# A change to a kernel

A Trainium2 kernel in raw Bass. Each change is traced through the code before it is run; then its result is given, and at the end why.

## The inputs

The reference program's inputs, by name, type and shape:

~~~text
x: float32 [4, 512, 512]
ctx_2048: float32 [4, 64, 512]
mask_BxS2_ik0: int32 [4, 64]
g_xattn: float32 [1]
g_ffn: float32 [1]
L0_xattn_Wq: float32 [512, 512]
L0_xattn_bq: float32 [512]
L0_xattn_Wk: float32 [512, 512]
L0_xattn_bk: float32 [512]
L0_xattn_Wv: float32 [512, 512]
L0_xattn_bv: float32 [512]
L0_xattn_Wo: float32 [512, 512]
L0_xattn_bo: float32 [512]
L0_xattn_ln_gamma: float32 [512]
L0_xattn_ln_beta: float32 [512]
L0_xattn_residual_scale: float32 []
L0_ffn_gate_weight: float32 [8, 512]
L0_ffn_gate_up_proj: float32 [8, 2048, 512]
L0_ffn_down_proj: float32 [8, 512, 1024]
~~~

## The kernel

This version passes the check below. Parts that the changes do not touch are left out, as marked.

~~~python
import concourse.bass as bass
from concourse import mybir
from contextlib import ExitStack
ALU = mybir.AluOpType
ACT = mybir.ActivationFunctionType
AX = mybir.AxisListType
F32 = mybir.dt.float32
F32R = mybir.dt.float32r
I32 = mybir.dt.int32
F16 = mybir.dt.float16
P = 128
H = 512
KC = H // P
NB = 4
S = 512
TT = S // P
NT = NB * TT
TOK = NB * S
T = 64
# ... lines 20 to 22 left out
E = 8
I = 1024
# ... lines 25 to 31 left out
SLOTT = MAXT + 3
# ... lines 33 to 38 left out
RING = 4
def flamingo_gated_block(nc, x, ctx_t, consts, w_attn, b_rows, w_exp, out):
    st = ExitStack()
    with st:
        def sb(name, shape, dt=F32, scope=st):
            return scope.enter_context(nc.sbuf_tensor(name, shape, dt))
        def sem(name):
            return st.enter_context(nc.semaphore(name))
        bank = [st.enter_context(nc.psum_tensor(f"bank{i}", [P, 512], F32)) for i in range(8)]
# ... lines 48 to 53 left out
        ident = sb("ident", [P, P])
        logits = sb("logits", [P, NT, E])
# ... lines 56 to 59 left out
        gate_w = cst[:, NB + 2 * KC + 3:NB + 2 * KC + 3 + KC * E].rearrange("p (k e) -> p k e", k=KC)
# ... lines 61 to 85 left out
        dh = sb("dh", [P, TT, H], F32, pa)
        xr = sb("xr", [P, TT, H], F32, pa)
# ... lines 88 to 101 left out
        ht = sb("ht", [P, 2, KC, P], F32, pa)
# ... lines 103 to 136 left out
        rsh = sb("rsh", [P, TT], F32, pa)
# ... lines 138 to 192 left out
        wload = [sem(f"attn_weights{w}_loaded") for w in range(4)]
        cload, xload, rload, crload, setup = (sem(n) for n in
            ("constants_loaded", "x_loaded", "residual_loaded", "context_loaded", "pool_setup"))
        gates_ready, w_hi_done, w_lo_done = sem("gates_ready"), sem("attn_w_hi"), sem("attn_w_lo")
        dset, row_load = sem("vector_setup"), sem("bias_rows_loaded")
        wk_load = [sem(f"key_weight_chunk{k}_loaded") for k in range(1, KC)]
        wk_h, wk_l = sem("key_weight_hi"), sem("key_weight_lo")
        wv_load = [sem(f"value_weight_chunk{k}_loaded") for k in range(1, KC)]
        wv_h, wv_l = sem("value_weight_hi"), sem("value_weight_lo")
        ln_bias, ln_stats, ln_mean, ln_var, ln_rstd, hs_done = (sem(n) for n in
            ("ln_bias", "ln_stats", "ln_mean", "ln_var", "ln_rstd", "hs_done"))
        xt_tr, xt_h, xt_l = sem("xt_transposed"), sem("xt_hi_done"), sem("xt_lo_done")
        c_h, c_l, kv_mm, kv_sb, k_h, k_l, v_h, v_l = (sem(n) for n in
            ("context_hi", "context_lo", "kv_product", "kv_biased", "k_hi_placed", "k_lo_placed",
             "v_hi_placed", "v_lo_placed"))
        q_mm, q_h, q_l = sem("q_product"), sem("q_hi_done"), sem("q_lo_done")
        s_mm, s_clip, s_exp, e_h, e_l = (sem(n) for n in
            ("scores_product", "scores_clipped", "exp_done", "exp_hi_done", "exp_lo_done"))
        pair_mm, o_ev, den_c, den_r, r_h, r_l, r_mm, o_nd, o_h, o_l = (sem(n) for n in
            ("pair_product", "context_copied", "sums_copied", "sums_inverted", "inverse_hi", "inverse_lo",
             "inverse_spread", "context_normalised", "o_hi_done", "o_lo_done"))
        o_l2, last_xb = sem("o_lo_second_half_done"), sem("last_x_with_beta")
        d_mm, dstats, dmean, dvar, drstd, dgam, xb_done, x1_done = (sem(n) for n in
            ("delta_product", "delta_stats", "delta_mean", "delta_var", "delta_rstd",
             "delta_gamma", "x_with_beta", "x1_done"))
        hstats, hmean, hvar, hrstd, hbias, h_done = (sem(n) for n in
            ("h_stats", "h_mean", "h_var", "h_rstd", "h_bias", "h_done"))
        bo_done = sem("delta_bias_split")
        h_tr, h_ev, lg_mm, lg_done = (sem(n) for n in ("h_transposed", "h_evacuated", "logits_product", "logits_done"))
# ... lines 222 to 227 stand in the diff
        w_next, w_moved = sem("slot_weights_taken"), sem("slot_weights_moved")
        tables = sem("tables_ready")
        raw_in = [sem(f"raw_piece{p}_loaded") for p in range(GU + DH)]
        gu_hi, gu_split, dn_h, dn_split = (sem(n) for n in ("gu_hi_done", "gu_split_done", "down_hi_done", "down_split_done"))
        idx_g, idx_s, gath, scat = (sem(n) for n in ("gather_index", "scatter_index", "rows_gathered", "rows_scattered"))
        gt_tr, gt_h, gt_l = sem("slot_rows_transposed"), sem("slot_rows_hi"), sem("slot_rows_lo")
        gu_mm, silu_done, hid_done, hd_tr, hd_h, hd_l = (sem(n) for n in
            ("gate_up_product", "silu_done", "hidden_done", "hidden_transposed", "hidden_hi", "hidden_lo"))
        y_mm, y_ready, y_free = sem("down_product"), sem("y_ready"), sem("y_added")
        block = st.enter_context(nc.Block())
        def product3(eng, psum, a_hi, a_lo, b_hi, b_lo, n=KC, first=True, last=True):
            for k in range(n):
                for j, (a, b) in enumerate(((a_hi, b_hi), (a_hi, b_lo), (a_lo, b_hi))):
                    mm = eng.matmul(psum, a(k), b(k), start=(first and k == 0 and j == 0),
                                    stop=(last and k == n - 1 and j == 2))
            return mm
        k_bank = (bank[0], bank[1], bank[6], bank[7])
        LAST = NB - 1
        tail_bank = (bank[4], bank[5], bank[6], bank[7])
        weight_halves = ((wk_hi[:, :, :], wk_lo[:, :, :]), (wv_hi[:, :, :], wv_lo[:, :, :]),
                         (wq_hi[:, :, :], wq_lo[:, :, :]), (wo_hi[:, :, :], wo_lo[:, :, :]))
        def h_bank(t, tail):
            return bank[t if tail else t % 2]
        def v_heads(n, q, g):
            v = v_all[g * T:g * T + T, bass.ds(n + 1 - g, 1), :].rearrange("p o (m a d) -> p (o m) a d", m=KC, a=4)
# ... lines 253 to 256 left out
        def _(sp):
            sp.dma_start(c_raw[:, :, :], ctx_t).then_inc(crload, 16)
            for k in range(KC):
                sp.dma_start(raw[:, 0, k * H:(k + 1) * H], w_attn[0][:, k * H:(k + 1) * H]).then_inc(
                    wk_load[k - 1] if k else wload[0], 16)
            for k in range(KC):
                sp.dma_start(raw[:, 1, k * H:(k + 1) * H], w_attn[1][:, k * H:(k + 1) * H]).then_inc(
                    wv_load[k - 1] if k else wload[1], 16)
            sp.dma_start(xs[:, :, :], x_b[0]).then_inc(xload, 16)
            sp.dma_start(raw[:, 2, :], w_attn[2]).then_inc(wload[2], 16)
            sp.dma_start(rows[:, :, :], b_rows.partition_broadcast(P)).then_inc(row_load, 16)
            sp.dma_start(raw[:, 3, :], w_attn[3]).then_inc(wload[3], 16)
            for t in range(TT):
                sp.sem_inc(x1_store[t], 16)
                sp.sem_inc(h_store[t], 16)
            def stores(n):
                for t in range(TT):
                    sp.wait_ge(x1_done, n * TT + t + 1)
                    sp.dma_start(out_rows[n * TT + t], xr[:, t, :]).then_inc(x1_store[t], 16)
                    sp.wait_ge(h_done, n * TT + t + 1)
                    sp.dma_start(h_rows[n * TT + t], dh[:, t, :]).then_inc(h_store[t], 16)
            def batch(b, back):
                sp.wait_ge(hs_done, b * TT + TT)
                sp.dma_start(xs[:, :, :], x_b[b + 1]).then_inc(xload, 16)
                if back:
# ... lines 282 to 288 stand in the diff
            with sp.Fori(1, LAST) as b:
                batch(b, True)
            stores(LAST - 1)
            sp.wait_ge(o_l, NT)
            sp.wait_ge(o_l2, KC)
            sp.wait_ge(e_l, NB * PAIRS)
            for p in range(2):
                sp.dma_start(raw[:, p, :], w_exp[0, p]).then_inc(raw_in[p], 16)
            sp.wait_ge(d_mm, NT)
            for p in range(2, GU):
                sp.dma_start(raw[:, p, :], w_exp[0, p]).then_inc(raw_in[p], 16)
            stores(LAST)
            for t in range(TT):
                sp.wait_ge(x1_store[t], 16 * (NB + 1))
                sp.wait_ge(h_store[t], 16 * (NB + 1))
            sp.wait_ge(lg_done, TT + NT)
            for p in range(GU, GU + DH):
                sp.dma_start(raw[:, p, :], w_exp[0, p]).then_inc(raw_in[p], 16)
            sp.wait_ge(cw_ready, 1)
            sp.dma_start(h_cw, cw[:, :, :]).then_inc(cw_store, 16)
            sp.wait_ge(gath, 16)
            with sp.Fori(1, E) as e:
                for p in range(GU):
                    sp.wait_ge(gu_split, (e - 1) * GU + p + 1)
                    sp.dma_start(raw[:, p, :], w_exp[e, p]).then_inc(raw_in[p], 16)
                for p in range(DH):
                    sp.wait_ge(dn_split, (e - 1) * DH + p + 1)
                    sp.dma_start(raw[:, GU + p, :], w_exp[e, GU + p]).then_inc(raw_in[GU + p], 16)
        @block.vector
        def _(dve):
            dve.sem_inc(hd_l, 2)
            dve.sem_inc(lg_done, TT)
            dve.wait_ge(crload, 16)
            dve.wait_ge(c_h, 1)
            dve.tensor_tensor(c_lo[:, :, :], c_raw[:, :, :], f32(c_hi[:, :, :]), ALU.subtract).then_inc(c_l, 1)
            def split_weight(w):
                hi, lo = (a.rearrange("p k n -> p (k n)") for a in weight_halves[w])
                dve.wait_ge(w_hi_done, w - 1)
                if w == 3:
                    dve.scalar_tensor_tensor(out=lo, in0=raw[:, w, :], scalar=tg[:, 2:3], in1=f32(hi),
                                             op0=ALU.mult, op1=ALU.subtract).then_inc(w_lo_done, 1)
                else:
                    dve.tensor_tensor(lo, raw[:, w, :], f32(hi), ALU.subtract).then_inc(w_lo_done, 1)
            def ln_statistics(n, tiles=range(TT)):
# ... lines 333 to 345 left out
                dve.tensor_scalar(mn_a[:, :], mv_a[:, :, 0], -1.0, None, ALU.mult)
                dve.tensor_scalar(ve_a[:, :], mv_a[:, :, 1], EPS, None, ALU.add).then_inc(ln_var, 1)
            def x_low(n, k, first=False):
                dve.wait_ge(xt_h, n * KC + k + 1)
                dve.tensor_tensor(xt_lo[:, k, :], (k_bank[k] if first else bank[k % 2])[:, :], f32(xt_hi[:, k, :]),
                                  ALU.subtract).then_inc(xt_l, 1)
            def q_low(n, m):
                dve.wait_ge(q_h, n * KC + m + 1)
                dve.scalar_tensor_tensor(out=q_lo[:, m, :], in0=bank[2 + m % 2][:, :], scalar=bcol[:, 0, m:m + 1],
                                         in1=f32(q_hi[:, m, :]), op0=ALU.add, op1=ALU.subtract).then_inc(q_l, 1)
            def k_low(n):
                for g in range(4):
# ... lines 358 to 360 left out
                    dve.tensor_tensor(kbd_lo[r, :, c], k_all[r, :, bass.ds(n * T, T)], f32(kbd_hi[r, :, c]),
                                      ALU.subtract).then_inc(k_l, 1)
            def v_low(n):
                for i in range(4):
# ... lines 365 to 367 left out
                    dve.tensor_tensor(vbd_lo[r, :, q, 2 * q + g, :], v_heads(n, q, g),
                                      f32(vbd_hi[r, :, q, 2 * q + g, :]), ALU.subtract).then_inc(v_l, 1)
            def invert_sums(n):
# ... lines 371 to 374 left out
                dve.tensor_scalar(r_two[0:LO_ROW + NH, :], rden[:, :], 1.0, None, ALU.mult).then_inc(r_h, 1)
                dve.wait_ge(r_h, n + 1)
                dve.tensor_tensor(r_two[2 * LO_ROW:3 * LO_ROW + NH, :], rden[:, :], f32(r_two[0:LO_ROW + NH, :]),
                                  ALU.subtract).then_inc(r_l, 1)
            def normalise(n, m):
                dve.wait_ge(r_mm, n * KC + m + 1)
                dve.wait_ge(o_ev, n * KC + m + 1)
                dve.tensor_tensor(o_un[:, m, :], bank[m % 2][:, :], o_un[:, m, :], ALU.mult).then_inc(o_nd, 1)
            def update_and_residual(n, u, r, last=False):
                delta = None if u is None else tail_bank[u] if last else bank[2 + u % 2]
                if r is not None:
                    dve.wait_ge(dgam, n * TT + r + 1)
                    dve.wait_ge(drstd, n * TT + r + 1)
# ... lines 388 to 393 stand in the diff
                                             in1=(xs if last else xr)[:, r, :],
                                             op0=ALU.mult, op1=ALU.add).then_inc(x1_done, 1)
                    dve.wait_ge(x1_done, n * TT + r + 1)
                    dve.bn_stats(st6h[:, r, :], xr[:, r, :]).then_inc(hstats, 1)
                if u is not None:
                    dve.wait_ge(d_mm, n * TT + u + 1)
# ... lines 400 to 405 left out
                    dve.wait_ge(hmean, n * TT + r + 1)
                    dve.tensor_scalar(veh[:, r:r + 1], mvh[:, r, 1:2], EPS, None, ALU.add).then_inc(hvar, 1)
                if u is not None:
                    plain(dve)
                    dve.wait_ge(dstats, n * TT + u + 1)
                    dve.bn_aggr(mv[:, u, :], st6[:, u, :]).then_inc(dmean, 1)
# ... lines 412 to 425 stand in the diff
                    dve.wait_ge(s_exp, b * PAIRS + s - 1)
                dve.tensor_scalar(sc[:, s % 2, :], bank[4 + s % 2][:, :], lim[:, bass.ds(b, 1)], -CLIP,
                                  ALU.min, ALU.max).then_inc(s_clip, 1)
            def scale_rows():
                dve.wait_ge(gates_ready, 1)
                dve.tensor_scalar(rows[:, 1, :], rows[:, 1, :], tg[:, 2:3], None, ALU.mult).then_inc(dset, 1)
                dve.tensor_scalar(rows[:, 2:4, :], rows[:, 2:4, :], tg[:, 0:1], None, ALU.mult).then_inc(dset, 1)
            def split_bias():
                dve.wait_ge(dset, 5)
                dve.wait_ge(setup, 22)
                dve.tensor_scalar(bo_two[0:1, :], rows[0:1, 1, :], 1.0, None, ALU.mult).then_inc(bo_done, 1)
                dve.tensor_scalar(bo_two[LO_ROW:LO_ROW + 1, :], rows[LO_ROW:LO_ROW + 1, 1, :], 1.0, None,
                                  ALU.mult).then_inc(bo_done, 1)
                dve.wait_ge(bo_done, 2)
                dve.tensor_tensor(bo_two[LO_ROW:LO_ROW + 1, :], rows[LO_ROW:LO_ROW + 1, 1, :],
                                  f32(bo_two[LO_ROW:LO_ROW + 1, :]), ALU.subtract).then_inc(bo_done, 1)
# ... lines 442 to 447 left out
            def batch(b, back):
                if back:
# ... lines 450 to 477 left out
                if back:
# ... lines 479 to 482 left out
                if not back:
# ... lines 484 to 493 left out
            for k in range(KC):
                dve.wait_ge(wk_h, k + 1)
                dve.tensor_tensor(wk_lo[:, k, :], raw[:, 0, k * H:(k + 1) * H], f32(wk_hi[:, k, :]),
                                  ALU.subtract).then_inc(wk_l, 1)
            for k in range(KC):
                dve.wait_ge(wv_h, k + 1)
                dve.tensor_tensor(wv_lo[:, k, :], raw[:, 1, k * H:(k + 1) * H], f32(wv_hi[:, k, :]),
                                  ALU.subtract).then_inc(wv_l, 1)
            ln_statistics(0)
            dve.wait_ge(kv_mm, 1)
            dve.wait_ge(cload, 16)
            for m in range(KC):
                kb = dve.tensor_scalar(k_all[:, m, :], k_bank[m][:, 0:NB * T], bcol[:, 1, m:m + 1], None, ALU.add)
                if m % 2 == 1:
                    kb.then_inc(kv_sb, 1)
            dve.tensor_scalar(tg[:, 2:3], gsc[:, 2:3], 0.0, 0.3, ALU.max, ALU.min).then_inc(dset, 1)
            dve.tensor_scalar(lim[:, :], mask_sb[:, :], 0.5, 2.0 * CLIP, ALU.is_gt, ALU.mult).then_inc(dset, 1)
            split_weight(2)
# ... lines 512 to 517 stand in the diff
            k_low(0)
            q_low(0, 0)
            dve.wait_ge(dset, 2)
            dve.tensor_scalar(lim[:, :], lim[:, :], -CLIP, None, ALU.add).then_inc(dset, 1)
            dve.wait_ge(dset, 3)
            q_low(0, 1)
            clip(0, 0, True)
# ... lines 525 to 527 left out
            def normalise_half(half, m):
# ... lines 529 to 532 left out
                dve.tensor_tensor(o_un[:, m, cols], tail_bank[m][:, cols], o_un[:, m, cols], ALU.mult).then_inc(o_nd, 1)
            def first_half_low(m):
                dve.wait_ge(o_h, LAST * KC + m + 1)
                dve.tensor_tensor(o_lo[:, m, 0:S // 2], o_un[:, m, 0:S // 2], f32(o_hi[:, m, 0:S // 2]),
                                  ALU.subtract).then_inc(o_l, 1)
# ... lines 538 to 557 left out
            for t in range(TT + 1):
                update_and_residual(LAST, t if t < TT else None, t - 1 if t > 0 else None, last=True)
            for t in range(TT):
                keep_logits(NB - 1, t)
            def split_lo(dst, hi, p, done):
                dve.tensor_tensor(dst.rearrange("p k n -> p (k n)"), raw[:, p, :],
                                  f32(hi.rearrange("p k n -> p (k n)")), ALU.subtract).then_inc(done, 1)
# ... lines 565 to 572 left out
            def bc(ap):
                return ap.to_broadcast(NE3)
            dve.wait_ge(rt_pool, 12)
            dve.wait_ge(lg_done, TT + NT)
            def bc(ap):
                return ap.to_broadcast(NE3)
# ... lines 579 to 633 left out
            link(dve.tensor_tensor(ind[:, :, :], iota_tile[:, :].unsqueeze(1).to_broadcast([P, E, SLOTT]),
                                   tend[:, :, :].to_broadcast([P, E, SLOTT]), ALU.is_ge))
            link(dve.tensor_reduce(tabf[:, :, 0], ind[:, 0:E - 1, :].rearrange("p e n -> p n e"), AX.X, ALU.add))
            link(dve.memset(tabf[:, :, 1:4], 0.0))
            link(dve.tensor_tensor(tabf[:, 0:SLOTT - 1, 1], tabf[:, 1:SLOTT, 0], tabf[:, 0:SLOTT - 1, 0], ALU.subtract))
# ... lines 639 to 645 left out
            dve.tensor_tensor(gt_lo[:, :, :].rearrange("p k n -> p (k n)"), bank[6][:, :],
                              f32(gt_hi[:, :, :].rearrange("p k n -> p (k n)")), ALU.subtract).then_inc(gt_l, 1)
# ... lines 648 to 651 left out
            with dve.Fori(0, used) as g:
                expert = dve.value_load(tile_tab[0:1, bass.ds(g, 1), 0:1].rearrange("p a b -> p (a b)"), min_val=0, max_val=E - 1)
                last = dve.value_load(tile_tab[0:1, bass.ds(g, 1), 1:2].rearrange("p a b -> p (a b)"), min_val=0, max_val=1)
                first = dve.value_load(tile_tab[0:1, bass.ds(g, 1), 2:3].rearrange("p a b -> p (a b)"), min_val=0, max_val=1)
                def hidden_lo(p):
                    dve.wait_ge(hd_h, g * GU + p + 1)
                    dve.tensor_tensor(hd_lo[:, 2 * p:2 * p + 2, :].rearrange("p k n -> p (k n)"),
                                      bank[4 + p % 2][:, 0:256],
                                      f32(hd_hi[:, 2 * p:2 * p + 2, :].rearrange("p k n -> p (k n)")),
                                      ALU.subtract).then_inc(hd_l, 1)
# ... lines 662 to 669 left out
                for p in range(GU):
                    dve.wait_ge(silu_done, g * GU + p + 1)
                    dve.tensor_tensor(hid[:, p, :], silu[:, p, :], bank[p][:, 256:512], ALU.mult).then_inc(hid_done, 1)
                    if p >= 2:
                        hidden_lo(p - 2)
                    if p < 2:
                        with dve.If(last):
# ... lines 677 to 683 left out
                dve.tensor_tensor(gt_lo[:, :, :].rearrange("p k n -> p (k n)"), bank[6][:, :],
                                  f32(gt_hi[:, :, :].rearrange("p k n -> p (k n)")), ALU.subtract).then_inc(gt_l, 1)
                with dve.If(last):
                    next_lo(2)
                    next_lo(3)
        @block.gpsimd
        def _(pool):
            pool.memset(ident[:, :], 0.0).then_inc(setup, 1)
            pool.wait_ge(setup, 1)
# ... lines 693 to 698 stand in the diff
            pool.memset(den[:, :], 1.0).then_inc(setup, 1)
            pool.wait_ge(setup, 14)
            for g in range(2):
                pool.memset(f32(hsel[g * T:g * T + T, NH - 2 + g:NH - 1 + g]), 1.0).then_inc(setup, 1)
            for i, row in enumerate((0, LO_ROW, 2 * LO_ROW, 3 * LO_ROW)):
                pool.wait_ge(setup, 16 + i)
# ... lines 705 to 711 left out
            def ln_inverse(n):
# ... lines 713 to 715 left out
                pool.tensor_tensor(nm_a[:, :], mn_a[:, :], rs_a[:, :], ALU.mult).then_inc(ln_bias, 1)
            def o_low(n, m):
                pool.wait_ge(o_h, n * KC + m + 1)
                pool.tensor_tensor(o_lo[:, m, :], o_un[:, m, :], f32(o_hi[:, m, :]), ALU.subtract).then_inc(o_l, 1)
            def add_beta(n, t):
                pool.wait_ge(rload, (n + 1) * 16)
                pool.tensor_tensor(xr[:, t, :], xr[:, t, :], rows[:, 3, :], ALU.add).then_inc(xb_done, 1)
# ... lines 723 to 725 left out
            def inverse_h(n, t):
                pool.wait_ge(hvar, n * TT + t + 1)
                pool.tensor_tensor(rsh[:, t:t + 1], veh[:, t:t + 1], mhalf[:, 0:1], ALU.pow).then_inc(hrstd, 1)
                plain(pool)
                pool.wait_ge(hrstd, n * TT + t + 1)
                pool.tensor_scalar(nmh[:, t:t + 1], mvh[:, t, 0:1], rsh[:, t:t + 1], -1.0,
                                   ALU.mult, ALU.mult).then_inc(hbias, 1)
            def ex_low(b, s):
                pool.wait_ge(e_h, b * PAIRS + s + 1)
                pool.tensor_tensor(ex_lo[:, s % RING, :], ex[:, s % 2, :], f32(ex_hi[:, s % RING, :]),
                                   ALU.subtract).then_inc(e_l, 1)
            def batch(b, back):
                if back:
# ... lines 739 to 811 left out
            for m in range(KC):
                pool.wait_ge(o_h, NT + m + 1)
                pool.tensor_tensor(o_lo[:, m, S // 2:S], o_un[:, m, S // 2:S], f32(o_hi[:, m, S // 2:S]),
                                   ALU.subtract).then_inc(o_l2, 1)
            inverse_delta(LAST - 1, 2)
            inverse_h(LAST - 1, 1)
            last_x_beta(0)
            inverse_delta(LAST - 1, 3)
            inverse_h(LAST - 1, 2)
            last_x_beta(1)
            inverse_h(LAST - 1, 3)
            for t in range(TT + 1):
# ... lines 824 to 829 stand in the diff
            pool.wait_ge(rt, weight_step[0])
            pool.tensor_tensor(w_oh[:, :, :, :], oh[:, :, :, :], wk[:, :, :].unsqueeze(3).to_broadcast(NE4),
                               ALU.mult).then_inc(rt_pool, 1)
            pool.wait_ge(rt_pool, 13)
            pool.tensor_tensor(cw[:, :, :], w_oh[:, 0, :, :], w_oh[:, 1, :, :], ALU.add).then_inc(cw_ready, 1)
            pool.wait_ge(rt, tile_step[0])
            for t in range(NT):
                pool.tensor_scalar(tok_tile[:, 1, t, :], iota_tile[:, :], tile_f[:, 1, t:t + 1], tok1[:, t:t + 1],
                                   ALU.is_equal, ALU.mult).then_inc(entry_tok, 1)
            pool.wait_ge(slots, 1)
            for t in range(TT):
                pool.wait_ge(h_store[t], 16 * (NB + 1))
            pool.wait_ge(cw_store, 16)
            pool.wait_ge(pad_store, 80)
            def gather(rows):
                pool.indirect_dma_start(out=xg[:, 0:HW], out_offset=None, in_=h_dram[:, :],
                                        in_offset=bass.IndirectOffsetOnAxis(ap=rows, axis=0)
# ... lines 847 to 857 left out
            with pool.Fori(0, used) as g:
# ... lines 859 to 862 left out
                pool.tensor_copy(g_idx[:, :], slot_idx[:, bass.ds(g + 2, 1)]).then_inc(idx_g, 1)
# ... lines 864 to 867 left out
                pool.tensor_copy(s_idx[:, :], slot_idx[:, bass.ds(g, 1)]).then_inc(idx_s, 1)
# ... lines 869 to 871 left out
                pool.indirect_dma_start(out=out[:, :],
                                        out_offset=bass.IndirectOffsetOnAxis(ap=s_idx[:, 0:1], axis=0),
# ... lines 874 to 878 left out
            for t in range(TT):
                pool.wait_ge(x1_store[t], 16 * (NB + 1))
        @block.scalar
        def _(act):
            act.sem_inc(y_free, 1)
            act.wait_ge(crload, 16)
            act.activation(c_hi[:, :, :], c_raw[:, :, :], ACT.Copy).then_inc(c_h, 1)
            def split_weight(w):
                act.wait_ge(wload[w], 16)
                hi = weight_halves[w][0].rearrange("p k n -> p (k n)")
                if w == 3:
                    act.wait_ge(dset, 1)
                    act.activation(hi, raw[:, w, :], ACT.Copy, scale=tg[:, 2:3]).then_inc(w_hi_done, 1)
                else:
                    act.activation(hi, raw[:, w, :], ACT.Copy).then_inc(w_hi_done, 1)
            def normalise_x(n, tiles=range(TT)):
                act.wait_ge(ln_bias, n + 1)
                for t in tiles:
                    act.activation(hs[:, t, :], xs[:, t, :], ACT.Identity, scale=rs_a[:, t:t + 1],
                                   bias=nm_a[:, t:t + 1]).then_inc(hs_done, 1)
            def x_high(n, chunks=range(KC), first=False):
                for k in chunks:
                    act.wait_ge(xt_tr, n * KC + k + 1)
                    act.activation(xt_hi[:, k, :], (k_bank[k] if first else bank[k % 2])[:, :], ACT.Copy).then_inc(xt_h, 1)
# ... lines 903 to 906 left out
            def k_high(n):
                for g in range(4):
                    r = slice(g * HD, g * HD + HD)
                    act.activation(kbd_hi[r, :, (g % 2) * T:(g % 2) * T + T], k_all[r, :, bass.ds(n * T, T)],
                                   ACT.Copy).then_inc(k_h, 1)
            def v_high(n):
                for i in range(4):
                    q, g = i // 2, i % 2
                    act.activation(vbd_hi[g * T:g * T + T, :, q, 2 * q + g, :], v_heads(n, q, g),
                                   ACT.Copy).then_inc(v_h, 1)
            def o_high(n, m):
                act.wait_ge(o_nd, n * KC + m + 1)
                act.activation(o_hi[:, m, :], o_un[:, m, :], ACT.Copy).then_inc(o_h, 1)
            def normalise_h(n, t):
                act.wait_ge(x1_done, n * TT + t + 1)
                act.wait_ge(hbias, n * TT + t + 1)
                act.activation(dh[:, t, :], xr[:, t, :], ACT.Identity, scale=rsh[:, t:t + 1],
                               bias=nmh[:, t:t + 1]).then_inc(h_done, 1)
            def h_copy(n, t, tail=False):
                act.wait_ge(h_tr, n * TT + t + 1)
                if tail and t >= 2:
                    act.wait_ge(lg_mm, n * TT + t - 1)
                act.activation(ht[:, t % 2, :, :].rearrange("p k n -> p (k n)"), h_bank(t, tail)[:, :],
# ... lines 930 to 937 stand in the diff
                    act.wait_ge(e_l, b * PAIRS + s - 1)
                act.activation(ex[:, s % 2, :], sc[:, s % 2, :], ACT.Exp, scale=INV_SCALE).then_inc(s_exp, 1)
                act.wait_ge(s_exp, b * PAIRS + s + 1)
                if not first:
                    act.wait_ge(pair_mm, b * PAIRS + s - RING + 1)
                act.activation(ex_hi[:, s % RING, :], ex[:, s % 2, :], ACT.Copy).then_inc(e_h, 1)
            def o_copy(b, m, back):
                act.wait_ge(pair_mm, b * PAIRS + 2 * m + 2)
                if back:
                    act.wait_ge(o_l, (b - 1) * KC + m + 1)
                act.activation(o_un[:, m, :], bank[6][:, :], ACT.Copy).then_inc(o_ev, 1)
            def copy_sums(b):
                act.wait_ge(pair_mm, b * PAIRS + PAIRS)
                for half in range(2):
                    dn = act.activation(den[half * LO_ROW:half * LO_ROW + NH, :],
                                        bank[7][0:NH, half * (S // 2):(half + 1) * (S // 2)], ACT.Copy, scale=1.0 + 1e-8)
                dn.then_inc(den_c, 1)
            def batch(b, back):
                def exps(s):
                    act.wait_ge(s_clip, b * PAIRS + s + 1)
                    act.wait_ge(e_l, b * PAIRS + s - 1)
                    act.activation(ex[:, s % 2, :], sc[:, s % 2, :], ACT.Exp, scale=INV_SCALE).then_inc(s_exp, 1)
# ... lines 960 to 962 left out
                    act.activation(ex_hi[:, s % RING, :], ex[:, s % 2, :], ACT.Copy).then_inc(e_h, 1)
                if back:
                    for m in range(KC):
                        o_high(b - 1, m)
                    o_copy(b, 0, back)
                    exps(4)
                    exps(5)
                    o_copy(b, 1, back)
# ... lines 971 to 974 left out
                    normalise_h(b - 1, 0)
                    o_copy(b, 2, back)
                    x_high(b + 1, range(2, KC))
                    normalise_h(b - 1, 1)
                else:
# ... lines 980 to 982 left out
                    o_copy(b, 0, back)
# ... lines 984 to 986 left out
                    o_copy(b, 1, back)
# ... lines 988 to 990 left out
                    o_copy(b, 2, back)
# ... lines 992 to 994 left out
                if back:
                    h_copy(b - 1, 0)
                    normalise_h(b - 1, 2)
# ... lines 998 to 1005 left out
                if back:
                    normalise_h(b - 1, 3)
# ... lines 1008 to 1011 left out
                if back:
                    h_copy(b - 1, 2)
                    keep_logits(b - 1, 1)
                q_high(b + 1, 2)
                if back:
                    h_copy(b - 1, 3)
                exp_and_high(b + 1, 2)
                if back:
                    keep_logits(b - 1, 2)
                exp_and_high(b + 1, 3)
                q_high(b + 1, 3)
                if back:
                    keep_logits(b - 1, 3)
            for k in range(KC):
                act.wait_ge(wk_load[k - 1] if k else wload[0], 16)
                act.activation(wk_hi[:, k, :], raw[:, 0, k * H:(k + 1) * H], ACT.Copy).then_inc(wk_h, 1)
            act.dma_start(cst[:, :], consts).then_inc(cload, 16)
            for k in range(KC):
                act.wait_ge(wv_load[k - 1] if k else wload[1], 16)
                act.activation(wv_hi[:, k, :], raw[:, 1, k * H:(k + 1) * H], ACT.Copy).then_inc(wv_h, 1)
            split_weight(2)
            act.wait_ge(cload, 16)
# ... lines 1034 to 1049 left out
            def o_high_half(half):
                cols = slice(half * (S // 2), (half + 1) * (S // 2))
                act.wait_ge(d_mm, (LAST - 1 + half) * TT + 2 * (1 - half))
                for m in range(KC):
                    act.wait_ge(o_nd, (LAST + half) * KC + m + 1)
                    act.activation(o_hi[:, m, cols], o_un[:, m, cols], ACT.Copy).then_inc(o_h, 1)
# ... lines 1056 to 1062 left out
            exp_and_high(LAST, 7)
            o_copy(LAST, 2, True)
            copy_sums(LAST)
            o_copy(LAST, 3, True)
            normalise_h(LAST - 1, 0)
            h_copy(LAST - 1, 0)
# ... lines 1069 to 1093 stand in the diff
            first_gu(2)
            act.wait_ge(rt, diff_step[0])
            act.activation(wk[:, 1, :], wk[:, 1, :], ACT.Exp).then_inc(rt_act, 1)
            first_gu(3)
            act.wait_ge(tables, 1)
            act.wait_ge(gt_tr, 1)
            act.activation(gt_hi[:, :, :].rearrange("p k n -> p (k n)"), bank[6][:, :], ACT.Copy).then_inc(gt_h, 1)
            act.activation(w_nxt[:, :], xg[:, H:H + 1], ACT.Copy).then_inc(w_next, 1)
            act.wait_ge(w_next, 1)
            act.activation(w_cur[:, :], w_nxt[:, :], ACT.Copy).then_inc(w_moved, 1)
            used = act.value_load(n_tiles[0:1, 0:1], min_val=1, max_val=MAXT)
            act.preload_act_table(ACT.Silu)
            with act.Fori(0, used) as g:
                expert = act.value_load(tile_tab[0:1, bass.ds(g, 1), 0:1].rearrange("p a b -> p (a b)"), min_val=0, max_val=E - 1)
                last = act.value_load(tile_tab[0:1, bass.ds(g, 1), 1:2].rearrange("p a b -> p (a b)"), min_val=0, max_val=1)
                first = act.value_load(tile_tab[0:1, bass.ds(g, 1), 2:3].rearrange("p a b -> p (a b)"), min_val=0, max_val=1)
                def hidden_hi(p):
                    act.wait_ge(hd_tr, g * GU + p + 1)
                    act.activation(hd_hi[:, 2 * p:2 * p + 2, :].rearrange("p k n -> p (k n)"),
                                   bank[4 + p % 2][:, 0:256], ACT.Copy).then_inc(hd_h, 1)
# ... lines 1114 to 1121 left out
                for p in range(GU):
# ... lines 1123 to 1126 left out
                    if p < 3:
                        with act.If(last):
# ... lines 1129 to 1135 left out
                act.activation(gt_hi[:, :, :].rearrange("p k n -> p (k n)"), bank[6][:, :], ACT.Copy).then_inc(gt_h, 1)
                act.wait_ge(w_moved, g + 1)
                act.activation(w_nxt[:, :], xg[:, bass.ds(expert + last + H, 1)], ACT.Copy).then_inc(w_next, 1)
                with act.If(last):
# ... lines 1140 to 1143 left out
                act.activation(y_sb[:, :], bank[7][:, :], ACT.Copy, scale=w_cur[:, 0:1]).then_inc(y_ready, 1)
                act.wait_ge(y_ready, g + 2)
                act.wait_ge(w_next, g + 2)
                act.activation(w_cur[:, :], w_nxt[:, :], ACT.Copy).then_inc(w_moved, 1)
        @block.tensor
        def _(pe):
            pe.sem_inc(y_ready, 1)
            pe.wait_ge(setup, 2)
            def stay_busy(n, psum):
                for _ in range(n):
                    pe.transpose(psum[:, 0:P], ident[:, :], ident[:, :])
            def x_transposes(n, chunks=range(KC)):
                pe.wait_ge(hs_done, n * TT + TT)
                for k in chunks:
                    if k >= 2:
                        pe.wait_ge(xt_l, n * KC + k - 1)
                    for t in range(TT):
                        tr = pe.transpose(bank[k % 2][:, t * P:(t + 1) * P], hs[:, t, k * P:(k + 1) * P], ident[:, :])
                    tr.then_inc(xt_tr, 1)
            def first_x_transposes():
                for t in range(TT):
                    pe.wait_ge(hs_done, t + 1)
                    for k in range(KC):
                        tr = pe.transpose(k_bank[k][:, t * P:(t + 1) * P], hs[:, t, k * P:(k + 1) * P], ident[:, :])
                        if t == TT - 1:
                            tr.then_inc(xt_tr, 1)
            def q_product(n, m):
                for k in range(KC):
                    if m == 0:
                        pe.wait_ge(xt_l, n * KC + k + 1)
                    mm = product3(pe, bank[2 + m % 2][:, :], lambda _: wq_hi[:, k, m * P:(m + 1) * P],
                                  lambda _: wq_lo[:, k, m * P:(m + 1) * P], lambda _: xt_hi[:, k, :],
                                  lambda _: xt_lo[:, k, :], n=1, first=(k == 0), last=(k == KC - 1))
                mm.then_inc(q_mm, 1)
            def scores(b, m):
# ... lines 1179 to 1183 left out
                for j, (k_, q_) in enumerate(((kbd_hi, q_hi), (kbd_hi, q_lo), (kbd_lo, q_hi))):
                    for half in range(2):
                        r = slice(half * 64, half * 64 + 64)
                        mm = pe.matmul(bank[4 + half][:, :], k_[r, m, :], q_[r, m, :], start=(j == 0), stop=(j == 2))
                        if j == 2:
                            mm.then_inc(s_mm, 1)
            def pv(b, s, back):
# ... lines 1191 to 1194 left out
                if j == 0 and (m >= 1 or back):
                    pe.wait_ge(o_ev, b * KC + m)
                if s == 0 and back:
                    pe.wait_ge(den_c, b)
                product3(pe, bank[6][:, :],
                         lambda k: vbd_hi[:, m, j, :, :].rearrange("p a d -> p (a d)"),
                         lambda k: vbd_lo[:, m, j, :, :].rearrange("p a d -> p (a d)"),
                         lambda k: ex_hi[:, s % RING, :], lambda k: ex_lo[:, s % RING, :], n=1, first=(j == 0), last=(j == 1))
                at = NH - 2 - 2 * s
                for a, e_ in enumerate((ex_hi, ex_lo)):
                    mm = pe.matmul(bank[7][:, :], hsel[:, at:at + P], e_[:, s % RING, :],
                                   start=(s == 0 and a == 0), stop=(s == PAIRS - 1 and a == 1))
                mm.then_inc(pair_mm, 1)
            def spread(n, m):
                if m == 0:
                    pe.wait_ge(r_l, n + 1)
                    pe.wait_ge(lg_done, n * TT + TT)
                if m >= 2:
                    pe.wait_ge(o_nd, n * KC + m - 1)
                for half in range(2):
                    cols = slice(half * (S // 2), (half + 1) * (S // 2))
                    mm = pe.matmul(bank[m % 2][:, cols], bsel[:, half, m, :, :].rearrange("p a d -> p (a d)"), r_two[:, :],
                                   start=True, stop=True)
                mm.then_inc(r_mm, 1)
            def o_product(n, t):
                if t >= 2:
                    pe.wait_ge(dgam, n * TT + t - 1)
                for k in range(KC):
                    if t == 0:
                        pe.wait_ge(o_l, n * KC + k + 1)
                    mm = product3(pe, bank[2 + t % 2][:, :],
                                  lambda _: o_hi[:, k, t * P:(t + 1) * P], lambda _: o_lo[:, k, t * P:(t + 1) * P],
                                  lambda _: wo_hi[:, k, :], lambda _: wo_lo[:, k, :],
                                  n=1, first=(k == 0), last=False)
                pe.matmul(bank[2 + t % 2][:, :], two_rows[:, :], bo_two[:, :], start=False, stop=True).then_inc(d_mm, 1)
            def last_spread():
                pe.wait_ge(r_l, NB)
                pe.wait_ge(s_clip, NB * PAIRS)
                pe.wait_ge(o_ev, NT)
                for m in range(KC):
                    for half in range(2):
                        cols = slice(half * (S // 2), (half + 1) * (S // 2))
                        mm = pe.matmul(tail_bank[m][:, cols], bsel[:, half, m, :, :].rearrange("p a d -> p (a d)"), r_two[:, :],
                                       start=True, stop=True)
                    mm.then_inc(r_mm, 1)
            def last_o_product(t):
                pe.wait_ge(o_nd, NT + t + 1)
                if t == 2:
                    pe.wait_ge(o_l2, KC)
                for k in range(KC):
                    if t == 0:
                        pe.wait_ge(o_l, LAST * KC + k + 1)
                    mm = product3(pe, tail_bank[t][:, :],
                                  lambda _: o_hi[:, k, t * P:(t + 1) * P], lambda _: o_lo[:, k, t * P:(t + 1) * P],
                                  lambda _: wo_hi[:, k, :], lambda _: wo_lo[:, k, :],
# ... lines 1250 to 1260 stand in the diff
                for k in range(KC):
                    mm = pe.matmul(h_bank(t, tail)[:, 0:E], ht[:, t % 2, k, :], gate_w[:, k, :],
                                   start=(k == 0), stop=(k == KC - 1))
                mm.then_inc(lg_mm, 1)
            def v_product(n, psum, first=False):
                two = slice(n * T, n * T + 2 * T)
                for k in range(KC):
                    if first:
                        pe.wait_ge(wv_l, k + 1)
                    mm = product3(pe, psum[:, :], lambda _: c_hi[:, k, two], lambda _: c_lo[:, k, two],
                                  lambda _: wv_hi[:, k, :], lambda _: wv_lo[:, k, :], n=1, first=(k == 0), last=(k == KC - 1))
                mm.then_inc(kv_mm, 1)
            def first_half(b):
# ... lines 1274 to 1280 left out
                pe.wait_ge(kv_sb, 2 + NB + 1)
# ... lines 1282 to 1285 left out
            def batch(b, back):
                if back:
# ... lines 1288 to 1308 left out
                    h_transposes(b - 1, 0)
                else:
                    first_half(b)
                pv(b, 6, back)
                if back:
                    pe.wait_ge(dgam, b * TT - 1)
                q_product(b + 1, 0)
                if back:
                    pe.wait_ge(xt_l, b * KC + KC + 4)
                    h_transposes(b - 1, 1)
                    router(b - 1, 0)
                pv(b, 7, back)
                if back:
# ... lines 1322 to 1324 left out
                if back:
                    h_transposes(b - 1, 2)
                    router(b - 1, 1)
# ... lines 1328 to 1330 left out
                if back:
                    h_transposes(b - 1, 3)
                    router(b - 1, 2)
                pe.wait_ge(q_l, b * KC + KC + 2)
                q_product(b + 1, 3)
                if back:
                    router(b - 1, 3)
            stay_busy(30, bank[3])
            pe.wait_ge(c_l, 1)
            for k in range(KC):
                pe.wait_ge(wk_l, k + 1)
                for m in range(KC):
                    mm = product3(pe, k_bank[m][:, 0:NB * T], lambda _: wk_hi[:, k, m * P:(m + 1) * P],
                                  lambda _: wk_lo[:, k, m * P:(m + 1) * P], lambda _: c_hi[:, k, 0:NB * T],
                                  lambda _: c_lo[:, k, 0:NB * T], n=1, first=(k == 0), last=(k == KC - 1))
            mm.then_inc(kv_mm, 1)
            pe.wait_ge(setup, 22)
            v_product(3, bank[5], True)
# ... lines 1349 to 1354 stand in the diff
            pe.wait_ge(kv_sb, 5)
            q_product(0, 1)
            pe.wait_ge(kv_sb, 6)
            scores(0, 0)
            pe.wait_ge(q_l, 1)
            q_product(0, 2)
# ... lines 1361 to 1380 left out
            o_product(LAST - 1, 1)
            pv(LAST, 6, True)
            pv(LAST, 7, True)
            o_product(LAST - 1, 2)
            h_transposes(LAST - 1, 0)
            last_spread()
# ... lines 1387 to 1403 stand in the diff
                router(NB - 1, t, tail=True)
            stay_busy(22, bank[7])
            pe.wait_ge(rt_pool, 12)
            pe.wait_ge(rt, sel_step[0])
            selv = sel[:, :, :].rearrange("p t e -> p (t e)")
            width = (NT + 1) * E
            pe.matmul(bank[0][:, 0:width], upper[:, :], selv, start=True, stop=False, skip_group_check=True)
            for s in range(1, NT + 1):
                mm = pe.matmul(bank[0][:, s * E:width], ones[:, :], selv[:, 0:width - s * E],
                               start=False, stop=(s == NT), skip_group_check=True)
            mm.then_inc(rt_pe, 1)
            stay_busy(16, bank[7])
            for c in range(TOPK):
                for t in range(NT):
# ... lines 1418 to 1420 left out
                    mm = pe.matmul(bank[2][:, 0:SLOTT], oh_place[:, c, t, :], tok_tile[:, c, t, :],
                                   start=(c == 0 and t == 0), stop=(c == TOPK - 1 and t == NT - 1))
            mm.then_inc(rt_pe, 1)
            stay_busy(22, bank[7])
            pe.wait_ge(tables, 1)
            def slot_rows(n):
                pe.wait_ge(gath, n * 16 + 16)
                for k in range(KC):
                    tr = pe.transpose(bank[6][:, k * P:(k + 1) * P], xg[:, k * P:(k + 1) * P], ident[:, :])
                tr.then_inc(gt_tr, 1)
            slot_rows(0)
            stay_busy(6, bank[7])
            used = pe.value_load(n_tiles[0:1, 0:1], min_val=1, max_val=MAXT)
            with pe.Fori(0, used) as g:
                expert = pe.value_load(tile_tab[0:1, bass.ds(g, 1), 0:1].rearrange("p a b -> p (a b)"), min_val=0, max_val=E - 1)
                def hidden_t(p):
                    pe.wait_ge(hid_done, g * GU + p + 1)
                    pe.wait_ge(hd_l, g * GU + p + 1)
                    for c in range(2):
                        tr = pe.transpose(bank[4 + p % 2][:, c * P:(c + 1) * P], hid[:, p, c * P:(c + 1) * P], ident[:, :])
                    tr.then_inc(hd_tr, 1)
                def down(c):
# ... lines 1443 to 1448 left out
                    mm = product3(pe, bank[7][:, :], lambda k: hd_hi[:, c, :], lambda k: hd_lo[:, c, :],
                                  lambda k: dn_hi[:, c // 4, c % 4, :], lambda k: dn_lo[:, c // 4, c % 4, :],
                                  n=1, first=(c == 0), last=(c == IC - 1))
                    if c == IC - 1:
                        mm.then_inc(y_mm, 1)
# ... lines 1454 to 1502 left out
~~~

## The check

Each version is built for the chip and then run in the instruction-level simulator with its race detector on. The run must end, and the outputs must be finite and agree with the reference within bounds. A version can fail by a data race, a semaphore race, a deadlock, NaN or inf, wrong values, a read of memory that it has not written, or a refusal by the build. The simulator fills memory that was never written with NaN and refuses most reads of bytes that still belong to an earlier tile.

## Change 1, to the kernel above

~~~diff
--- before.py
+++ after.py
@@ -222,6 +222,7 @@
         x1_store = [sem(f"x1_tile{t}_stored") for t in range(TT)]
         h_store = [sem(f"h_tile{t}_stored") for t in range(TT)]
         pad_store = sem("pad_rows_stored")
+        gate_ones, gate_mm, gate_centred = (sem(n) for n in ("gate_mean_selector", "gate_mean_product", "gate_centred"))
         entry, entry_tok = sem("slot_entries_placed"), sem("slot_entries_token")
         rt, rt_pool, rt_act, rt_pe = (sem(n) for n in ("routing_vector", "routing_pool", "routing_act", "routing_product"))
         slots, cw_ready, cw_store = sem("slots_ready"), sem("combine_weights_ready"), sem("combine_weights_stored")
@@ -282,7 +283,9 @@
                     stores(b - 1)
                 for t in range(TT):
                     sp.wait_ge(x1_store[t], (b + 1) * 16)
-                if not back:
+                if back:
+                    sp.wait_ge(h_tr, b * TT)
+                else:
                     sp.wait_ge(kv_mm, 1 + NB)
                 sp.dma_start(xr[:, :, :], x_b[b]).then_inc(rload, 16)
             batch(0, False)
@@ -388,6 +391,7 @@
                     if last:
                         dve.wait_ge(last_xb, r + 1)
                         dve.wait_ge(x1_store[r], 16 * NB)
+                        dve.wait_ge(h_tr, (n - 1) * TT + r + 1)
                     else:
                         dve.wait_ge(xb_done, n * TT + r + 1)
                     dve.scalar_tensor_tensor(out=xr[:, r, :], in0=dh[:, r, :], scalar=rs[:, r:r + 1],
@@ -412,14 +416,13 @@
                     dve.wait_ge(dmean, n * TT + u + 1)
                     dve.tensor_scalar(ve[:, u:u + 1], mv[:, u, 1:2], EPS, None, ALU.add).then_inc(dvar, 1)
                     dve.wait_ge(h_store[u], (n + 1) * 16)
-                    if last:
-                        dve.wait_ge(h_tr, (n - 1) * TT + u + 1)
                     dve.scalar_tensor_tensor(out=dh[:, u, :], in0=delta[:, :], scalar=mv[:, u, 0:1],
                                              in1=rows[:, 2, :], op0=ALU.subtract, op1=ALU.mult).then_inc(dgam, 1)
             def keep_logits(n, t):
                 dve.wait_ge(lg_mm, n * TT + t + 1)
-                dve.tensor_copy(logits[:, bass.ds(n * TT + t, 1), :].rearrange("p a e -> p (a e)"),
-                                h_bank(t, True)[:, 0:E]).then_inc(lg_done, 1)
+                dve.wait_ge(hrstd, n * TT + t + 1)
+                dve.tensor_scalar(logits[:, bass.ds(n * TT + t, 1), :].rearrange("p a e -> p (a e)"),
+                                  h_bank(t, True)[:, 0:E], rsh[:, t:t + 1], None, ALU.mult).then_inc(lg_done, 1)
             def clip(b, s, first=False):
                 dve.wait_ge(s_mm, b * PAIRS + s + 1)
                 if not first:
@@ -512,6 +515,9 @@
             dve.wait_ge(row_load, 16)
             v_bias(0, (NB, 0))
             v_bias(2, (2,))
+            dve.wait_ge(gate_mm, 1)
+            dve.tensor_tensor(gate_w, gate_w, bank[2][:, 0:E].unsqueeze(1).to_broadcast([P, KC, E]),
+                              ALU.subtract).then_inc(gate_centred, 1)
             for k in range(KC):
                 x_low(0, k, True)
             v_bias(1, (1,))
@@ -693,6 +699,7 @@
             pool.affine_select(out=ident[:, :], in_=ident[:, :], compare_op=ALU.not_equal, fill=1.0,
                                base=0, pattern=[[-1, P]], channel_multiplier=1).then_inc(setup, 1)
             pool.memset(mhalf[:, :], -0.5).then_inc(setup, 1)
+            pool.memset(ht[:, 0, 0, :], 1.0 / H).then_inc(gate_ones, 1)
             for tile in (kbd_hi, kbd_lo, vbd_hi, vbd_lo, hsel, two_rows, bo_two, bsel, r_two):
                 pool.memset(f32(tile[:]), 0.0).then_inc(setup, 1)
             pool.memset(ones_s[:, :, :, :], 1.0).then_inc(setup, 1)
@@ -824,6 +831,7 @@
                 if t < TT:
                     inverse_delta(LAST, t)
                 if t >= 1:
+                    pool.wait_ge(lg_done, LAST * TT + t)
                     inverse_h(LAST, t - 1)
                 if t < 2:
                     last_x_beta(t + 2)
@@ -930,8 +938,9 @@
                                ACT.Copy).then_inc(h_ev, 1)
             def keep_logits(n, t):
                 act.wait_ge(lg_mm, n * TT + t + 1)
+                act.wait_ge(hrstd, n * TT + t + 1)
                 act.activation(logits[:, bass.ds(n * TT + t, 1), :].rearrange("p a e -> p (a e)"),
-                               h_bank(t, False)[:, 0:E], ACT.Copy).then_inc(lg_done, 1)
+                               h_bank(t, False)[:, 0:E], ACT.Copy, scale=rsh[:, t:t + 1]).then_inc(lg_done, 1)
             def exp_and_high(b, s, first=False):
                 act.wait_ge(s_clip, b * PAIRS + s + 1)
                 if not first:
@@ -1069,25 +1078,23 @@
             o_high_half(0)
             o_high_half(1)
             keep_logits(LAST - 1, 0)
+            h_copy(LAST - 1, 1)
             normalise_h(LAST - 1, 1)
-            h_copy(LAST - 1, 1)
-            normalise_h(LAST - 1, 2)
             keep_logits(LAST - 1, 1)
             h_copy(LAST - 1, 2)
+            normalise_h(LAST - 1, 2)
+            h_copy(LAST - 1, 3)
+            keep_logits(LAST - 1, 2)
             normalise_h(LAST - 1, 3)
-            keep_logits(LAST - 1, 2)
-            h_copy(LAST - 1, 3)
             keep_logits(LAST - 1, 3)
             def split_hi(dst, p, done):
                 act.activation(dst.rearrange("p k n -> p (k n)"), raw[:, p, :], ACT.Copy).then_inc(done, 1)
             def first_gu(p):
                 act.wait_ge(raw_in[p], 16)
                 split_hi(g_hi[:, p, :, :], p, gu_hi)
-            normalise_h(NB - 1, 0)
             for t in range(TT):
                 h_copy(NB - 1, t, tail=True)
-                if t < TT - 1:
-                    normalise_h(NB - 1, t + 1)
+                normalise_h(NB - 1, t)
             act.wait_ge(d_mm, NT)
             first_gu(0)
             first_gu(1)
@@ -1250,11 +1257,11 @@
                                   n=1, first=(k == 0), last=False)
                 pe.matmul(tail_bank[t][:, :], two_rows[:, :], bo_two[:, :], start=False, stop=True).then_inc(d_mm, 1)
             def h_transposes(n, t, tail=False):
-                pe.wait_ge(h_done, n * TT + t + 1)
-                if t >= 2 and not tail:
+                pe.wait_ge(x1_done, n * TT + t + 1)
+                if t >= 2 and not tail or t < 2 and tail:
                     pe.wait_ge(lg_done, n * TT + TT + t - 1)
                 for k in range(KC):
-                    tr = pe.transpose(h_bank(t, tail)[:, k * P:(k + 1) * P], dh[:, t, k * P:(k + 1) * P], ident[:, :])
+                    tr = pe.transpose(h_bank(t, tail)[:, k * P:(k + 1) * P], xr[:, t, k * P:(k + 1) * P], ident[:, :])
                 tr.then_inc(h_tr, 1)
             def router(n, t, tail=False):
                 pe.wait_ge(h_ev, n * TT + t + 1)
@@ -1349,6 +1356,11 @@
             v_product(0, bank[4])
             v_product(1, bank[3])
             pe.wait_ge(kv_sb, 2)
+            pe.wait_ge(gate_ones, 1)
+            pe.wait_ge(cload, 16)
+            for k in range(KC):
+                mm = pe.matmul(bank[2][:, 0:E], ht[:, 0, 0, :], gate_w[:, k, :], start=(k == 0), stop=(k == KC - 1))
+            mm.then_inc(gate_mm, 1)
             first_x_transposes()
             pe.wait_ge(w_lo_done, 1)
             q_product(0, 0)
@@ -1387,17 +1399,16 @@
             o_product(LAST - 1, 3)
             router(LAST - 1, 0)
             last_o_product(0)
+            h_transposes(LAST - 1, 1)
             last_o_product(1)
-            h_transposes(LAST - 1, 1)
-            last_o_product(2)
             router(LAST - 1, 1)
             h_transposes(LAST - 1, 2)
-            last_o_product(3)
+            last_o_product(2)
             router(LAST - 1, 2)
             h_transposes(LAST - 1, 3)
+            last_o_product(3)
+            router(LAST - 1, 3)
             pe.wait_ge(dgam, LAST * TT + 1)
-            stay_busy(6, tail_bank[0])
-            router(LAST - 1, 3)
             for t in range(TT):
                 h_transposes(NB - 1, t, tail=True)
                 stay_busy(6, tail_bank[0])
~~~

### Trace

1. The hunks, in order.
   - Semaphores: adds `gate_ones`, `gate_mm`, `gate_centred`.
   - SP `batch`: with `back`, `wait_ge(h_tr, b * TT)` before reloading `xr`.
   - DVE residual: an `h_tr` wait before the last batch's write of `xr[:, r, :]`; the one before `dh[:, u, :]` is removed.
   - DVE `keep_logits`: waits `hrstd` and multiplies by `rsh`.
   - DVE start: subtracts `bank[2][:, 0:E]` from `gate_w` in place.
   - Pool: memsets `ht[:, 0, 0, :]` to 1/H; waits on `lg_done` before the last `inverse_h` calls.
   - ACT: `keep_logits` scales by `rsh`; tail order of `h_copy`, `normalise_h`, `keep_logits` changes.
   - PE: `h_transposes` reads `xr` after `x1_done`, with an `lg_done` wait for tail t<2; a gate mean product goes into bank 2; the tail is reordered and one `stay_busy` is dropped.

2. Arithmetic. The old logits are sum_h (x_h - mean)·rstd·W_h. The new ones are rstd·sum_h x_h·(W_h - colmean W). Since sum_h x_h·colmean W = mean(x)·sum_h W_h, they are equal. The product of an all-1/H `lhsT` [128,128] with `gate_w[:, k, :]` over k=0..3 sums 512 rows and puts the mean on all 128 partitions. All operands are fp32, as in the router. `dh` is still normalised and stored for the gather. Values close.

3. First reads of the new operands. `ht` is written by the pool memset and PE has `wait_ge(gate_ones, 1)`. `gate_w` comes by the `cst` DMA; PE waits `cload` 16, and DVE did so before `k_all`. The memset does not touch `setup`: ident 1, select 2, mhalf 3, nine tiles 12, ones_s 13, den 14, which matches `wait_ge(setup, 14)`. The later write of `ht` by `h_copy` waits `h_tr`, from PE instructions behind the gate product.

4. Is bank 2 free, and is it kept until DVE has read it? The printed products before it use banks 0, 1, 6, 7, then 5, 4, 3. The next writer is `q_product(0, 0)`, which waits `xt_l` 1 before its first matmul. `x_low(0, 0)` stands behind the subtraction on DVE, and ScalarE/VectorE queues are strict FIFO by the Trainium skill (PSUM page). DVE reads one PSUM input and one SBUF input, a legal pair. Closed.

5. Nobody waits on `gate_centred`. Can the router read uncentred weights? The first `router(0, 0)` follows `q_product(0, 0)`, whose `xt_l` increments come from later DVE instructions than the subtraction. The subtraction must be finished for these to finish in a FIFO engine; the code's `kb.then_inc` on odd m alone uses the same property. Closed by `pe.wait_ge(xt_l, n * KC + k + 1)`.

6. Could the start deadlock? DVE waits `gate_mm` after `v_bias(2, (2,))`. PE needs `kv_sb` 2, given earlier on DVE, `gate_ones` and `cload`. None depends on an instruction behind DVE's wait. PE's `first_x_transposes` follows the gate product, and `x_low` follows the subtraction. Closed.

7. `xr` now has a PE reader. For b=1, SP waits `h_tr` 4, the four transposes of batch 0; for b=2 it waits 8. DVE and pool write `xr` behind `rload` or `xb_done`. Could the wait close a cycle through pool's `add_beta(b, t)`? `h_transposes(b-1, 3)` needs x1 tile 3, `lg_done` for tile 1, and therefore `hrstd` tile 1. SP's preceding `stores(b - 1)` already needed `h_done` tile 3, which needs `hbias` tile 3, so inverses of batch b-1 already stand before the load. It also follows `pv(b, 7)`, needing `ex_low(b, 7)`; pool's batch order is left out, so this corner stays unproved.

8. Last batch, `xr[:, r, :]`. DVE waits `h_tr` at 8+r+1, covering PE. `x1_store[r]` 64 is the initial 16 plus three stores. ACT's read is covered by the earlier `h_store[r]` 64, which implies `h_done`. `dh` is no longer read by PE, so dropping its wait is sound.

9. `rsh` has a later reader in `keep_logits`. For a middle batch n, `spread(n, 0)` waits `lg_done` 4n+4, the initial 4 plus 4n, before the chain to `hvar(n)`. `last_spread` has no such wait. Pool's new one for `inverse_h(LAST, t-1)` is 12+t; tile t-1 of batch 2 gives 4+8+t. It matches for t=1 and t=4.

10. Can a DVE increment of `lg_done` stand in for an ACT one there? DVE's first in the tail needs `lg_mm` 13, hence `h_ev` 13 from `h_copy(NB-1, 0)`, which is behind ACT's `keep_logits(LAST - 1, 3)`. Closed.

11. Reordered tail, run by hand. ACT: copy 0, both o halves, logits 0, copy 1, normalise 1, logits 1, copy 2, normalise 2, copy 3, logits 2, normalise 3, logits 3. PE: router 0, product 0, transpose 1, product 1, router 1, transpose 2 (`lg_done` 13), product 2, router 2, transpose 3 (14), product 3, router 3.
   - Copy 3 needs transpose 3, which needs router 2 (copy 2) and logits 1: both earlier on ACT.
   - Product 2 needs `o_l2`, from pool after ACT's second o half, which precedes logits 0.
   - Normalise 2 needs pool's `inverse_h(LAST-1, 2)`, placed after the o_l2 loop and without the new `lg_done` wait.
   - Pool's wait 13 sits behind all inverses of batch 2.
   - `ht[0]` is rewritten after logits 0 waited `lg_mm`, and `ht[1]` after logits 1.
   No cycle appears.

12. Tail banks. t=0 rewrites bank 0, last read by logits 2, with `lg_done` 12+4-1=15=4+8+3; t=1 waits 16 for logits 3. Banks 2 and 3 held deltas of batch 2; `dgam` 13 implies those reads. `stay_busy` in bank 4 is after the same `dgam` 13. Router output follows `h_ev` of the same tile. `h_copy` for t=2 waits `lg_mm` 13 and protects `ht[0]`.

13. Earlier `h_transposes(b-1, 0)` in bank 0. The old `h_done` tile 0 preceded ACT's `x_high` of chunk 2, so it never guarded that chunk; the guard lies in left-out lines, unlike the printed `xt_l` wait for tile 1. Old logits in banks 0 and 1 are guarded by `spread`'s `lg_done` wait.

14. Reuse of the `pa` space after the tail: DVE now reads `rsh` later than ACT's last normalisation, while ACT runs `first_gu` after `d_mm` 16. Where `g_hi` lies is left out. SP's weights for p>=GU wait `lg_done` 20, which covers the PE reads of `xr` and the DVE reads of `rsh`.

15. The riskiest new access is pool's rewrite of `rsh` against the late scaling of batch 2, closed by `pool.wait_ge(lg_done, LAST * TT + t)`. Next is the reload of `xr` over PE's reads, closed by `sp.wait_ge(h_tr, b * TT)`. The remaining doubt is the hidden pool order and the hidden placement of `g_hi`. The printed lines show no fault, so a pass is forecast.

Verdict before the run: it passes the check (chance of passing: 84 in 100).

### Result

The version passed the check. It also gave the right result on a Trainium2 chip.

## Why change 1 passed

A near version failed with a data race:

~~~text
RaceCondition: Single-core race (core 0)
WRITE(rsh) without proper synchronization with prior op READ(rsh) which is Activation instruction #228, but this WRITE is only synchronized with Activation instructions through #227.
Prior Instruction I-2197 : ACT Activation wait:S[h_rstd]>=9 out=[dt.float32@logits_set+64:[[128, 128], [1, 8]]] in=[dt.float32@bank0_set:[[512, 128], [1, 8]], 0, dt.float32@rsh_set:[[4, 128], [1, 1]], 0] func=ActivationFunctionType.Copy  update:S[logits_done]++1
[cut]
~~~

From that version to this one:

~~~diff
--- before.py
+++ after.py
@@ -832,4 +832,5 @@
                     inverse_delta(LAST, t)
                 if t >= 1:
+                    pool.wait_ge(lg_done, LAST * TT + t)
                     inverse_h(LAST, t - 1)
                 if t < 2:
~~~

The change adds a late reader of `rsh`: `keep_logits` now scales by `rsh[:, t:t + 1]`. `rsh` has only TT = 4 columns, so `inverse_h(LAST, 0)` overwrites the column that `keep_logits(LAST - 1, 0)` reads. Earlier batches are held by `spread`'s `pe.wait_ge(lg_done, n * TT + TT)`; `last_spread` has no such wait.

The near version lacks `pool.wait_ge(lg_done, LAST * TT + t)` and races. I-2197 is an ACT Copy that waits `h_rstd` >= 9, writes logits at +64 (tile 8) and reads `rsh` at column 0: `keep_logits(LAST - 1, 0)`. The message names only WRITE(rsh); the writer is likely Pool's `inverse_h(LAST, 0)`. Its ordering stops at #227, likely the last `o_high_half(1)` activation, printed just before that `keep_logits` and awaited by Pool as `o_h` 20.

With the line, t = 1 waits for 13: 4 initial, 8 from batches 0 and 1, 1 for this read. At t = 4 it waits for 16, covering tile 3. All inverses of batch 2 stand before this loop on Pool, so no cycle forms.

The rule is the message's: a write must be synchronised with the prior read. The guarding counts come from the code. This version passed in the simulator and, separately, gave the right result on the chip; the near version on a chip is not run.

The trace in hindsight. The forecast was right. Steps 9 and 15 decided it: they named the rewrite of `rsh` against the late scaling and the Pool line that closes it, and the near version's message bears this out. Recounted: 13 and 16 in step 9, 13 and 14 in step 11, 15 and 16 in step 12, 20 in step 14 all hold. Steps 7, 13 and 14 rested partly on left-out lines: Pool's batch order, the guard of bank 0 before `h_transposes(b - 1, 0)`, and the place of `g_hi`. The pass settles that none of these makes a fault the check finds in this version; it does not show which hidden line guards each.

To carry over. When a scale is moved from before a product to after it, recheck every rewrite of the small statistic buffer against its new, later reader, above all in a tail path that lacks the wait the steady loop has.
